# A change to a kernel

A Trainium2 kernel in raw Bass. Each change is traced through the code before it is run; then its result is given, and at the end why.

## The inputs

From the reference program:

~~~python
kernel_name = 'mk_dlrm_tower_d1_rec_r8_6bf48a'
~~~

The reference program's inputs, by name, type and shape:

~~~text
dense_ctx: float32 [512, 16]
ids: int32 [512, 39]
tbl_0: float32 [12500, 16]
tbl_1: float32 [1000, 16]
tbl_2: float32 [125000, 16]
tbl_3: float32 [1000, 16]
tbl_4: float32 [125000, 16]
tbl_5: float32 [12500, 16]
tbl_6: float32 [1000, 16]
tbl_7: float32 [125000, 16]
tbl_8: float32 [12500, 16]
tbl_9: float32 [1000, 16]
tbl_10: float32 [12500, 16]
tbl_11: float32 [125000, 16]
tbl_12: float32 [125000, 16]
tbl_13: float32 [125000, 16]
tbl_14: float32 [1250, 16]
tbl_15: float32 [1000, 16]
tbl_16: float32 [125000, 16]
tbl_17: float32 [1000, 16]
tbl_18: float32 [1250, 16]
tbl_19: float32 [12500, 16]
tbl_20: float32 [125000, 16]
tbl_21: float32 [12500, 16]
tbl_22: float32 [125000, 16]
tbl_23: float32 [125000, 16]
tbl_24: float32 [1000, 16]
tbl_25: float32 [1000, 16]
tbl_26: float32 [125000, 16]
tbl_27: float32 [1000, 16]
tbl_28: float32 [1250, 16]
tbl_29: float32 [125000, 16]
tbl_30: float32 [12500, 16]
tbl_31: float32 [125000, 16]
tbl_32: float32 [12500, 16]
tbl_33: float32 [12500, 16]
tbl_34: float32 [12500, 16]
tbl_35: float32 [125000, 16]
tbl_36: float32 [12500, 16]
tbl_37: float32 [12500, 16]
tbl_38: float32 [1000, 16]
W_top1: float32 [400, 512]
b_top1: float32 [512]
W_top2: float32 [512, 256]
b_top2: float32 [256]
W_top3: float32 [256, 1]
L0_rec_W0: float32 [128, 1521]
L0_rec_b0: float32 [128]
L0_rec_W1: float32 [128, 4992]
L0_rec_b1: float32 [128]
L0_rec_W2: float32 [128, 4992]
L0_rec_b2: float32 [128]
~~~

## The kernel

This version passes the check below. Lines that stand in the diff are not repeated here, as marked.

~~~python
import concourse.bass as bass
from concourse import mybir
from contextlib import ExitStack
FP32 = mybir.dt.float32
FP32R = mybir.dt.float32r
INT32 = mybir.dt.int32
ALU = mybir.AluOpType
ACT = mybir.ActivationFunctionType
AX = mybir.AxisListType
B, F, D, H, CTX = 512, 39, 16, 128, 16
TOP1, TOP2 = 512, 256
BLOCK_B, MACRO_B, TILE_B = 128, 32, 8
BLOCKS = B // BLOCK_B
MACROS = BLOCK_B // MACRO_B
TILES = MACRO_B // TILE_B
COLS = MACRO_B * D
SHIFTS = (F + 1) // 2
STACK = 3
ROWS = STACK * F
GROUPS = -(-SHIFTS // STACK)
SHIFT = [[k + GROUPS * i for i in range(STACK)] for k in range(GROUPS)]
GROUP_ROWS = [F * sum(s < SHIFTS for s in SHIFT[k]) for k in range(GROUPS)]
XX_ROWS = ROWS + GROUPS - 1
Z_RING = 3
QUADS = 10
# ... lines 26 to 34 stand in the diff
S_Z1 = 1
# ... lines 36 to 42 stand in the diff
C1 = TOP1 // 128
C2 = TOP2 // 128
W1_PARTS = 3
TILES_BLOCK = MACROS * TILES
CHAIN_TILE = 20
A_TILE = 5
SUM_TILE = 3
def need(engine, sem, value):
    if isinstance(value, int) and value <= 0:
        return
    engine.wait_ge(sem, value)
def build(nc, table, ids, base_d, eye_d, w0_d, w1_d, w2_d, b1_d, cols_d, wt1_d, wt2_d, ctx_d, out):
    with ExitStack() as ctx:
        def sb(name, shape, dt=FP32):
            return ctx.enter_context(nc.sbuf_tensor(name, shape, dt))
        def bank(name):
            return ctx.enter_context(nc.psum_tensor(name, [128, 512], FP32))
        def sem(name):
            return ctx.enter_context(nc.semaphore(name))
        row_of = sb("row_of", [ROWS, MACROS * BLOCKS * GATHERS], INT32)
        base = sb("base", [ROWS, MACROS * BLOCKS * GATHERS], INT32)
# ... lines 64 to 70 stand in the diff
        w2 = sb("w2", [H, F, H])
        g_all = sb("g_all", [H, GJ, BLOCK_B])
        w1_raw = g_all[:, 0:F, :].rearrange("k j h -> k (j h)")
        b1 = sb("b1", [128, H])
        cols = sb("cols", [128, C1 + 2 * C2 + 2])
        b2d = sb("b2d", [128, 1])
        wt1 = sb("wt1", [128, 3, TOP1])
        wt1c = sb("wt1c", [CTX, TOP1])
        wt2 = sb("wt2", [128, C1, TOP2])
        ctxt = sb("ctxt", [CTX, B])
        fac_a = sb("fac_a", [ROWS, 2, COLS])
# ... lines 82 to 87 stand in the diff
        x0t = sb("x0t", [128, 2, TILES, GJ])
        bd = sb("bd", [128, 2, TILES, TILE_B, GJ])
        start = sb("start", [128, 2, 3, H])
        prod = sb("prod", [128, 2, 4, 4 * H])
        parts = sb("parts", [128, 2, 8, H])
        chain = parts[:, :, 0:4, :]
        prod_sum = parts[:, :, 4:8, :].rearrange("p t a h -> p t (a h)")
        x2t = sb("x2t", [128, 2, H])
        z1 = sb("z1", [H, B])
        z2 = sb("z2", [H, BLOCK_B])
        z3 = sb("z3", [H, BLOCK_B])
        h1 = sb("h1", [128, C1, BLOCK_B])
        h2 = sb("h2", [128, C2, BLOCK_B])
        y = sb("y", [1, B])
        bt1 = [cols[:, c:c + 1] for c in range(C1)]
        bt2 = [cols[:, C1 + c:C1 + c + 1] for c in range(C2)]
        wt3 = [cols[:, C1 + C2 + c:C1 + C2 + c + 1] for c in range(C2)]
        b0 = cols[:, C1 + 2 * C2:C1 + 2 * C2 + 1]
        b2 = cols[:, C1 + 2 * C2 + 1:C1 + 2 * C2 + 2]
        p_u = [bank(f"p_u{i}") for i in range(RING)]
        p_x1 = bank("p_x1")
        p_g = bank("p_g")
        p_tower = bank("p_tower")
        idx_in = sem("idx_in")
        eye_in = sem("eye_in")
        w0_in = sem("w0_in")
        w1_in = [sem(f"w1_in{i}") for i in range(W1_PARTS)]
        w2_in = sem("w2_in")
        b1_in = sem("b1_in")
        cols_in = sem("cols_in")
# ... lines 118 to 123 stand in the diff
        w1l_made = sem("w1l_made")
        b2d_made = sem("b2d_made")
        x0_in = sem("x0_in")
        xx_in = sem("xx_in")
        xt_full = sem("xt_full")
        x0t_made = sem("x0t_made")
        a_in = [sem("a_in0"), sem("a_in1")]
        b_in = [sem(f"b_in{k}") for k in range(GROUPS)]
        z0_made = sem("z0_made")
        l0_added = sem("l0_added")
        x1f_made = sem("x1f_made")
        x1h_made = sem("x1h_made")
        x1l_made = sem("x1l_made")
        z1_made = sem("z1_made")
        bd_cleared = sem("bd_cleared")
        bd_in = [sem("bd_in0"), sem("bd_in1")]
        u_full = sem("u_full")
        a_scaled = sem("a_scaled")
        chained = sem("chained")
        summed = sem("summed")
        x2_made = sem("x2_made")
        g_full = sem("g_full")
        g_kept = sem("g_kept")
        z3_full = sem("z3_full")
        z3_made = sem("z3_made")
        h1_full = sem("h1_full")
        h1_made = sem("h1_made")
        h2_full = sem("h2_full")
        h2_made = sem("h2_made")
        y_full = sem("y_full")
        y_made = sem("y_made")
        stored = sem("stored")
        block = ctx.enter_context(nc.Block())
        def over_blocks(body):
            for n in range(BLOCKS):
# ... lines 159 to 185 stand in the diff
                                 ).then_inc(bd_in[par], 16)
            def body(n, has_prev, has_next):
                for m in range(MACROS):
                    M = n * MACROS + m
# ... lines 190 to 229 stand in the diff
                    p, m, t = tt % 2, tt // TILES, tt % TILES
                    pool.wait_ge(a_scaled, A_TILE * T + 3)
                    need(pool, x2_made, T - 1)
                    nc.gpsimd.tensor_tensor(out=prod_sum[:, p, :], in0=prod[:, p, 0, :], in1=prod[:, p, 1, :],
                                            op=ALU.add).then_inc(summed, 1)
                    for i in (2, 3):
                        pool.wait_ge(a_scaled, A_TILE * T + 2 + i)
# ... lines 237 to 259 stand in the diff
                nc.scalar.activation(x0t[:, par, :, 0:F],
# ... lines 261 to 273 stand in the diff
                act.wait_ge(g_full, T + 1)
                nc.scalar.activation(g_all[:, :, TILE_B * tt:TILE_B * (tt + 1)],
                                     p_g[:, 0:TILE_B * GJ].rearrange("h (b j) -> h j b", j=GJ),
                                     ACT.Copy).then_inc(g_kept, 1)
            def scale_quad(T, tt, q):
                p, par, t = tt % 2, (tt // TILES) % 2, tt % TILES
                act.wait_ge(u_full, QUADS * T + q + 1)
                if q == 0:
                    need(act, chained, CHAIN_TILE * (T - 2) + 4)
                    dst = start[:, p].rearrange("p a h -> p (a h)")
                else:
                    need(act, summed, SUM_TILE * (T - 2) + 3)
                    dst = prod[:, p, q // 2 - 1, :]
                u = p_u[(QUADS * tt + q) % RING]
                for i, j in enumerate(QUAD_J[q]):
                    last = nc.scalar.activation(dst[:, i * H:(i + 1) * H], u[:, i * H:(i + 1) * H], ACT.Copy,
                                                scale=x0t[:, par, t, j:j + 1])
                last.then_inc(a_scaled, 1)
            def tower_z(n):
                act.wait_ge(g_kept, TILES_BLOCK * (n + 1))
                nc.scalar.activation(z2[:], g_all[:, F, :], ACT.Copy).then_inc(z3_made, 1)
                act.wait_ge(z3_full, n + 1)
                nc.scalar.activation(z3[:], p_tower[:, 0:BLOCK_B], ACT.Identity, bias=b2d[:]).then_inc(z3_made, 1)
            def tower_h1(n, p_h1):
                act.wait_ge(h1_full, n + 1)
                for c in range(C1):
                    nc.scalar.activation(h1[:, c, :], p_h1[:, c * BLOCK_B:(c + 1) * BLOCK_B], ACT.Relu,
                                         bias=bt1[c]).then_inc(h1_made, 1)
            def tower_h2(n):
                act.wait_ge(h2_full, n + 1)
                for c in range(C2):
                    nc.scalar.activation(h2[:, c, :], p_tower[:, c * BLOCK_B:(c + 1) * BLOCK_B], ACT.Relu,
# ... lines 306 to 325 stand in the diff
                            if tt == 2:
                                need(act, z3_made, 2 * n)
                            keep_g(T - 2, (tt - 2) % TILES_BLOCK)
                        if has_prev and m == 0:
                            if s == S_Z3_OUT:
                                tower_z(n - 1)
                            if s == S_H1:
                                tower_h1(n - 1, p_tower)
                            if s == S_H2:
                                tower_h2(n - 1)
                            if s == S_Y:
# ... lines 337 to 355 stand in the diff
                keep_g(TILES_BLOCK * n + tt, tt)
            tower_z(n)
            tower_h1(n, p_u[0])
            tower_h2(n)
# ... lines 360 to 379 stand in the diff
            def chain_quad(T, tt, q):
                p, par, t = tt % 2, (tt // TILES) % 2, tt % TILES
                k = q // 2
                dve.wait_ge(u_full, QUADS * T + q + 1)
                if k == 0:
                    dve.wait_ge(a_scaled, A_TILE * T + 1)
                    need(dve, x2_made, T - 1)
                u = p_u[(QUADS * tt + q) % RING]
                for i, j in enumerate(QUAD_J[q]):
                    if k == 0:
                        add = b1[:] if i == 0 else start[:, p, i - 1, :]
                    else:
                        add = chain[:, p, i, :]
                        dve.wait_ge(chained, CHAIN_TILE * T + 4 * (k - 1) + i + 1)
                    nc.vector.scalar_tensor_tensor(
                        out=chain[:, p, i, :], in0=u[:, i * H:(i + 1) * H], scalar=x0t[:, par, t, j:j + 1],
                        in1=add, op0=ALU.mult, op1=ALU.add).then_inc(chained, 1)
            def fold_x2(T, p):
                dve.wait_ge(chained, CHAIN_TILE * (T + 1))
                dve.wait_ge(summed, SUM_TILE * (T + 1))
                need(dve, g_full, T - 1)
                nc.vector.tensor_reduce(out=x2t[:, p, :], in_=parts[:, p].rearrange("p a h -> p h a"),
                                        op=ALU.add, axis=AX.X).then_inc(x2_made, 1)
            def body(n, has_prev, has_next):
# ... lines 404 to 458 stand in the diff
                T0, q0 = divmod(QUADS * T + q - RING, QUADS)
                if T0 < 0:
                    return
                if q0 % 2 == 0:
                    pe.wait_ge(a_scaled, A_TILE * T0 + q0 // 2 + 1)
                else:
                    pe.wait_ge(chained, CHAIN_TILE * T0 + 4 * (q0 // 2 + 1))
            def quad(T, tt, q):
                par, t = (tt // TILES) % 2, tt % TILES
# ... lines 468 to 473 stand in the diff
                wl = w1l[:, js[0] * H:(js[-1] + 1) * H]
                nc.tensor.matmul(u, xh, wh, start=True, stop=False)
                nc.tensor.matmul(u, xh, wl, start=False, stop=False)
                nc.tensor.matmul(u, xl, wh, start=False, stop=True).then_inc(u_full, 1)
# ... lines 478 to 484 stand in the diff
            def tower_z3(n, j0, j1):
                if j0 == 0:
                    pe.wait_ge(g_kept, TILES_BLOCK * (n + 1))
                    pe.wait_ge(w2_in, 16)
                for j in range(j0, j1):
                    last = nc.tensor.matmul(p_tower[:, 0:BLOCK_B], w2[:, j, :], g_all[:, j, :],
                                            start=(j == 0), stop=(j == F - 1))
# ... lines 492 to 498 stand in the diff
                    nc.tensor.matmul(o, wt1[:, 0, h], z1[:, bass.ds(BLOCK_B * n, BLOCK_B)], start=(c == 0), stop=False)
                    nc.tensor.matmul(o, wt1c[:, h], ctxt[:, bass.ds(BLOCK_B * n, BLOCK_B)], start=False, stop=False)
            def tower_1_late(n, p_h1):
                pe.wait_ge(z3_made, 2 * (n + 1))
                for c in range(C1):
                    o, h = p_h1[:, c * BLOCK_B:(c + 1) * BLOCK_B], slice(c * 128, (c + 1) * 128)
                    nc.tensor.matmul(o, wt1[:, 1, h], z2[:], start=False, stop=False)
                    last = nc.tensor.matmul(o, wt1[:, 2, h], z3[:], start=False, stop=(c == C1 - 1))
                last.then_inc(h1_full, 1)
            def tower_2(n):
                for i in range(C1):
                    pe.wait_ge(h1_made, C1 * n + i + 1)
                    for c in range(C2):
                        last = nc.tensor.matmul(p_tower[:, c * BLOCK_B:(c + 1) * BLOCK_B], wt2[:, i, c * 128:(c + 1) * 128],
                                                h1[:, i, :], start=(i == 0 and c == 0),
                                                stop=(i == C1 - 1 and c == C2 - 1))
                last.then_inc(h2_full, 1)
            def tower_3(n):
                pe.wait_ge(h2_made, C2 * (n + 1))
                for i in range(C2):
# ... lines 519 to 538 stand in the diff
                            mm = (tt - 2) // TILES
                            layer2(T - 2, (tt - 2) % TILES_BLOCK, n * (MACROS // 2) + mm // 2, mm % 2)
                        if has_prev and m == 0:
                            if S_Z3 <= s < S_Z3_OUT:
                                tower_z3(n - 1, S_Z3_STEP * (s - S_Z3), min(F, S_Z3_STEP * (s - S_Z3 + 1)))
                            if s == S_H1:
                                pe.wait_ge(z3_made, 2 * n)
                                tower_1_early(n - 1, p_tower)
                                tower_1_late(n - 1, p_tower)
                            if s == S_H2:
                                pe.wait_ge(h1_made, C1 * n)
                                tower_2(n - 1)
# ... lines 551 to 562 stand in the diff
            pair = MACROS * BLOCKS // 2 - 1
            layer2(T - 1, TILES_BLOCK - 2, pair, 1)
            bank_free(T + 1, 0)
            tower_1_early(n, p_u[0])
            layer2(T, TILES_BLOCK - 1, pair, 1)
            tower_z3(n, 0, F)
            tower_1_late(n, p_u[0])
            tower_2(n)
            tower_3(n)
def kernel(**inputs):
    import numpy as np
    import concourse.bacc as bacc
    from concourse.bass_utils import run_bass_kernel_spmd
    x = {k: np.asarray(v) for k, v in inputs.items()}
    f32 = np.float32
    w0 = x["L0_rec_W0"].reshape(H, F, F)
    w0ab = np.zeros((STACK, F, 2, GROUPS, H), f32)
    for k in range(GROUPS):
        for i in range(STACK):
            a, b = (np.arange(F) - GROUPS * i) % F, (np.arange(F) + k) % F
            if SHIFT[k][i] < SHIFTS:
                w0ab[i, :, 0, k] = w0[:, a, b].T
            if 0 < SHIFT[k][i] < SHIFTS:
                w0ab[i, :, 1, k] = w0[:, b, a].T
    w0ab = w0ab.reshape(ROWS, 2 * GROUPS * H)
    w_j = {n: x[f"L0_rec_W{n}"].reshape(H, F, H).transpose(2, 1, 0).reshape(H, F * H) for n in (1, 2)}
    cols = np.concatenate([x["b_top1"].reshape(C1, 128).T, x["b_top2"].reshape(C2, 128).T,
                           x["W_top3"].reshape(C2, 128).T, x["L0_rec_b0"][:, None], x["L0_rec_b2"][:, None]], axis=1)
    sizes = [x[f"tbl_{f}"].shape[0] for f in range(F)]
    samples = np.pad(x["ids"].reshape(-1, MACRO_B, F), ((0, 0), (0, STACK * GATHERS - MACRO_B), (0, 0)))
    ids = samples.reshape(-1, STACK, GATHERS, F).transpose(1, 3, 0, 2).reshape(ROWS, -1)
    first_row = np.concatenate([[0], np.cumsum(sizes)[:-1]]).astype(np.int32)
    base = np.broadcast_to(np.tile(first_row, STACK)[:, None], ids.shape)
    arrays = {
        "table": np.concatenate([x[f"tbl_{f}"] for f in range(F)]),
        "ids": ids, "base": base,
        "eye": np.eye(2 * F, dtype=f32),
        "w0ab": w0ab, "w1": w_j[1], "w2": w_j[2],
        "b1": np.broadcast_to(x["L0_rec_b1"], (128, H)),
        "cols": cols, "wt1": x["W_top1"], "wt2": x["W_top2"], "ctx": x["dense_ctx"].T,
    }
    arrays = {k + "_in": np.ascontiguousarray(v) for k, v in arrays.items()}
    nc = bacc.Bacc("TRN2", target_bir_lowering=False, num_devices=1)
    def declare(name, a):
        return nc.dram_tensor(name, a.shape, mybir.dt.from_np(a.dtype), kind="ExternalInput").ap()
    args = [declare(name, a) for name, a in arrays.items()]
    out = nc.dram_tensor("out", (B, 1), FP32, kind="ExternalOutput").ap()
    build(nc, *args, out)
    result = run_bass_kernel_spmd(nc, [arrays], core_ids=[0])
    return result.results[0]["out"]
~~~

## The check

Each version is built for the chip and then run in the instruction-level simulator with its race detector on. The run must end, and the outputs must be finite and agree with the reference within bounds. A version can fail by a data race, a semaphore race, a deadlock, NaN or inf, wrong values, a read of memory that it has not written, or a refusal by the build. The simulator fills memory that was never written with NaN and refuses most reads of bytes that still belong to an earlier tile. The race detector takes semaphore waits and drains, with what follows from them, as order. Queue order serves between TensorE's matmuls and transposes, except in the row-tile case below; on another engine it does not order a compute instruction's write after an earlier compute instruction's read, whatever the distance. It also counts as data races, when nothing orders them, two engines on one PSUM bank and 32-partition quadrant, reads included; two matmuls from different row tiles of one tiling mode into one bank and quadrant; and two Pool instructions in which different Q7 cores both read or both write the same 16 partitions, the cores being counted from each operand's start partition. A wait on an engine's compute instruction covers its earlier compute instructions. Most reads of SBUF or PSUM bytes last written under another tensor's name are refused, padding included.

## Change 1, to the kernel above

~~~diff
--- before.py
+++ after.py
@@ -26,9 +26,19 @@
 GATHERS = -(-MACRO_B // STACK)
 GATHER_ROWS = [F * sum(c * GATHERS + g < MACRO_B for c in range(STACK)) for g in range(GATHERS)]
 STAGE_COLS = [D * min(GATHERS, MACRO_B - c * GATHERS) for c in range(STACK)]
-G_BATCH = [range(8, GATHERS), range(0, 3), range(3, 6), range(6, 8)]
-G_AHEAD = [2, 3, 3, 3]
 EMBS = 4
+FIRST_PARTS = [range(0, 3), range(3, 6), range(6, 8), range(8, GATHERS)]
+FIRST_G = [[(-((c - TILE_B * t) // STACK), -((c - TILE_B * (t + 1)) // STACK)) for c in range(STACK)]
+           for t in range(TILES)]
+FIRST_SAMPLES = [min(GATHERS, MACRO_B - c * GATHERS) for c in range(STACK)]
+REP_COLS = XX_ROWS
+F_X0, F_X0_OUT, F_PICK, F_PICK_OUT, F_XT_OUT, F_LAYER0, F_X1 = 0, 1, 3, 4, 5, 8, 9
+F_S_COLUMNS, F_S_XT = 31, 32
+F_S_PAIR = [30, 31, 32, 34, 35, 36, 37]
+F_S_ADD = [33, 34, 35, 36, 37, 38, 39]
+F_S_X1, F_S_Z1 = 39, 31
+GATHER_ORDER = [(M, g) for M in range(2, MACROS * BLOCKS) for g in range(GATHERS)]
+GATHER_QUOTA = [4] * 4 + [4, 4, 3, 3] + [3, 3, 3, 2] * (MACROS * BLOCKS - 2)
 S_COLUMNS = 2
 S_PAIR = [1 + 9 * k // 2 for k in range(GROUPS)]
 S_ADD = [s + 6 for s in S_PAIR]
@@ -36,7 +46,7 @@
 Q_X2 = 7
 Q_LAYER2 = 4
 S_Z3, S_Z3_STEP, S_Z3_OUT, S_H1, S_H2, S_Y = 15, 5, 23, 26, 31, 35
-QUAD_J = [list(range(36, 39))] + [list(range(4 * q, 4 * q + 4)) for q in range(9)]
+QUAD_J = [list(range(36, 39))] + [list(range(4 * q, 4 * q + 4)) for q in reversed(range(9))]
 SLOTS = TILES * QUADS
 RING = 5
 GJ = F + 1
@@ -64,7 +74,10 @@
         idx_all = sb("idx_all", [ROWS, MACROS * BLOCKS * GATHERS], INT32)
         emb = sb("emb", [ROWS, EMBS, GATHERS * D])
         xx = sb("xx", [XX_ROWS, 2, COLS])
-        eye = sb("eye", [2 * F, 2 * F])
+        eye = sb("eye", [ROWS, ROWS])
+        rep = sb("rep", [F, REP_COLS])
+        rep_a = sb("rep_a", [F, ROWS])
+        first_x0 = sb("first_x0", [F, COLS])
         w0 = sb("w0", [ROWS, GROUPS * H])
         w1h = sb("w1h", [H, F * H], FP32R)
         w1l = sb("w1l", [H, F * H], FP32R)
@@ -82,6 +95,7 @@
         fac_b = sb("fac_b", [ROWS, GROUPS, COLS])
         w0_parts = fac_b[:].rearrange("p k c -> p (k c)")[:, 0:2 * GROUPS * H].rearrange("p (a h) -> p a h", a=2)
         z0 = sb("z0", [ROWS, Z_RING, COLS])
+        first_z0 = z0[:].rearrange("p r c -> p (r c)")[:, 0:GROUPS * 128].rearrange("p (k c) -> p k c", c=128)
         x1f = sb("x1f", [H, COLS])
         x1h = sb("x1h", [H, 2, COLS], FP32R)
         x1l = sb("x1l", [H, 2, COLS], FP32R)
@@ -118,6 +132,23 @@
         tower_in = sem("tower_in")
         idx_made = sem("idx_made")
         gathered = [sem(f"gathered{i}") for i in range(EMBS)]
+        first_in = [sem(f"first_in{t}") for t in range(TILES)]
+        eye_cleared = sem("eye_cleared")
+        rep_in = sem("rep_in")
+        rep_a_made = sem("rep_a_made")
+        f_x0_full = sem("f_x0_full")
+        f_x0_made = sem("f_x0_made")
+        f_a_full = sem("f_a_full")
+        f_b_full = sem("f_b_full")
+        f_a_made = sem("f_a_made")
+        f_xt_full = sem("f_xt_full")
+        f_xt_made = sem("f_xt_made")
+        f_z_made = sem("f_z_made")
+        f_l0_full = sem("f_l0_full")
+        f_x1f_made = sem("f_x1f_made")
+        f_x1h_made = sem("f_x1h_made")
+        f_x1l_made = sem("f_x1l_made")
+        f_bd_in = sem("f_bd_in")
         ones_set = sem("ones_set")
         w0_summed = sem("w0_summed")
         w1h_made = sem("w1h_made")
@@ -159,27 +190,33 @@
                 body(n, n > 0, n < BLOCKS - 1)
         @block.sync
         def _(sp):
-            def spread(M, par, first=False):
+            def spread(M, par):
                 e = M % EMBS
-                sp.wait_ge(gathered[e], 16 * GATHERS * (M // EMBS + 1))
+                sp.wait_ge(gathered[e], 16 * GATHERS * (M // EMBS + (e > 0)))
                 at = 0
                 for c in range(STACK):
                     sp.dma_start(xx[0:F, par, at:at + STAGE_COLS[c]],
                                  emb[c * F:(c + 1) * F, e, 0:STAGE_COLS[c]]).then_inc(x0_in, 16)
                     at += STAGE_COLS[c]
-                sp.wait_ge(x0_in, 16 * STACK * (M + 1))
+                sp.wait_ge(x0_in, 16 * STACK * M)
                 for row in range(F, XX_ROWS, F):
                     rows = min(F, XX_ROWS - row)
                     sp.dma_start(xx[row:row + rows, par, :], xx[0:rows, par, :]).then_inc(xx_in, 16)
-                sp.wait_ge(xx_in, 16 * STACK * (M + 1))
+                sp.wait_ge(xx_in, 16 * STACK * M)
+                if M == 2:
+                    sp.wait_ge(f_z_made, 2 * TILES)
                 for i in range(STACK):
                     row = -GROUPS * i % F
                     sp.dma_start(fac_a[i * F:(i + 1) * F, par, :], xx[row:row + F, par, :]).then_inc(a_in[par], 16)
-                if first:
+                if M == 1:
                     sp.wait_ge(w0_summed, 1)
                 for k in range(GROUPS):
-                    need(sp, z0_made, GROUPS * (M - 1) + k + 1)
+                    need(sp, z0_made, GROUPS * (M - 2) + k + 1 if M > 1 else 0)
                     sp.dma_start(fac_b[0:GROUP_ROWS[k], k, :], xx[k:k + GROUP_ROWS[k], par, :]).then_inc(b_in[k], 16)
+            def place_first_bd(t, done):
+                for b in range(TILE_B):
+                    sp.dma_start(bd[b * D:(b + 1) * D, 0, t:t + 2, b, :], x0t[b * D:(b + 1) * D, 0, t:t + 2, :]
+                                 ).then_inc(done, 16)
             def place_bd(par):
                 for b in range(TILE_B):
                     sp.dma_start(bd[b * D:(b + 1) * D, par, :, b, :], x0t[b * D:(b + 1) * D, par, :, :]
@@ -190,40 +227,45 @@
                     if has_next or m < MACROS - 2:
                         spread(M + 2, m % 2)
                     elif m < MACROS - 1:
-                        sp.wait_ge(z0_made, GROUPS * (M + 2))
+                        sp.wait_ge(z0_made, GROUPS * (M + 1))
                     if has_next or m < MACROS - 1:
                         need(sp, g_full, TILES * M)
                         place_bd((m + 1) % 2)
             sp.dma_start(row_of[:], ids).then_inc(idx_in, 16)
             sp.dma_start(base[:], base_d).then_inc(idx_in, 16)
-            sp.dma_start(eye[:], eye_d).then_inc(eye_in, 16)
             sp.dma_start(fac_b[:].rearrange("p k c -> p (k c)")[:, 0:2 * GROUPS * H], w0_d).then_inc(w0_in, 16)
+            sp.dma_start(cols[:], cols_d).then_inc(cols_in, 16)
+            sp.dma_start(b1[:], b1_d).then_inc(b1_in, 16)
+            sp.wait_ge(first_in[0], 16 * len(FIRST_PARTS[0]))
             step = F * H // W1_PARTS
             for i in range(W1_PARTS):
-                sp.dma_start(w1_raw[:, i * step:(i + 1) * step], w1_d[:, i * step:(i + 1) * step]).then_inc(w1_in[i], 16)
-            sp.dma_start(cols[:], cols_d).then_inc(cols_in, 16)
-            sp.dma_start(b1[:], b1_d).then_inc(b1_in, 16)
-            spread(0, 0, first=True)
+                c = slice((W1_PARTS - 1 - i) * step, (W1_PARTS - i) * step)
+                sp.dma_start(w1_raw[:, c], w1_d[:, c]).then_inc(w1_in[i], 16)
+            sp.wait_ge(bd_cleared, 1)
+            sp.wait_ge(f_xt_made, 2)
+            place_first_bd(0, f_bd_in)
             spread(1, 1)
-            sp.wait_ge(x0t_made, 1)
-            sp.wait_ge(bd_cleared, 1)
-            place_bd(0)
+            sp.wait_ge(f_xt_made, TILES)
+            place_first_bd(2, bd_in[0])
             sp.dma_start(w2[:].rearrange("k j h -> k (j h)"), w2_d).then_inc(w2_in, 16)
             sp.dma_start(wt1[:], wt1_d[0:3 * 128, :].rearrange("(c p) n -> p c n", p=128)).then_inc(tower_in, 16)
             sp.dma_start(wt1c[:], wt1_d[3 * 128:3 * 128 + CTX, :]).then_inc(tower_in, 16)
             sp.dma_start(wt2[:], wt2_d.rearrange("(c p) n -> p c n", p=128)).then_inc(tower_in, 16)
-            sp.dma_start(ctxt[:], ctx_d).then_inc(tower_in, 16)
+            for c in range(STACK):
+                n, at = FIRST_SAMPLES[c], GATHERS * c
+                sp.dma_start(ctxt[:, c:MACRO_B:STACK], ctx_d[:, at:at + n], allow_slow_non_contiguous=True).then_inc(tower_in, 16)
+            sp.dma_start(ctxt[:, MACRO_B:B], ctx_d[:, MACRO_B:B]).then_inc(tower_in, 16)
             over_blocks(body)
             sp.wait_ge(y_made, BLOCKS)
             sp.dma_start(out.rearrange("b a -> a b"), y[:]).then_inc(stored, 16)
             sp.wait_ge(stored, 16)
         @block.gpsimd
         def _(pool):
-            def gather(M, g):
+            def gather(M, g, landed):
                 rows, e, at = GATHER_ROWS[g], M % EMBS, GATHERS * M + g
                 nc.gpsimd.indirect_dma_start(
                     out=emb[0:rows, e, g * D:(g + 1) * D], out_offset=None, in_=table,
-                    in_offset=bass.IndirectOffsetOnAxis(ap=idx_all[0:rows, at:at + 1], axis=0)).then_inc(gathered[e], 16)
+                    in_offset=bass.IndirectOffsetOnAxis(ap=idx_all[0:rows, at:at + 1], axis=0)).then_inc(landed, 16)
             def body(n, has_prev, has_next):
                 for tt in range(TILES_BLOCK):
                     T = n * TILES_BLOCK + tt
@@ -237,23 +279,43 @@
                         pool.wait_ge(summed, SUM_TILE * T + i - 1)
                         nc.gpsimd.tensor_tensor(out=prod_sum[:, p, :], in0=prod_sum[:, p, :], in1=prod[:, p, i, :],
                                                 op=ALU.add).then_inc(summed, 1)
-                    gathers = G_BATCH[t] if has_next or m < MACROS - G_AHEAD[t] else ()
-                    M = n * MACROS + m + G_AHEAD[t]
-                    if 0 in gathers:
-                        need(pool, x0_in, 16 * STACK * (M - EMBS + 1))
-                    for g in gathers:
-                        gather(M, g)
+                    at = sum(GATHER_QUOTA[:T])
+                    for M, g in GATHER_ORDER[at:at + GATHER_QUOTA[T]]:
+                        if g == 0 and M == EMBS:
+                            pool.wait_ge(f_x0_full, TILES)
+                        elif g == 0:
+                            need(pool, x0_in, 16 * STACK * (M - EMBS))
+                        gather(M, g, gathered[M % EMBS])
             pool.wait_ge(idx_made, 1)
-            for M in (0, 1):
-                for g in range(GATHERS):
-                    gather(M, g)
-            for g in range(8):
-                gather(2, g)
+            for t in range(TILES):
+                for g in FIRST_PARTS[t]:
+                    gather(0, g, first_in[t])
+            for g in range(GATHERS):
+                gather(1, g, gathered[1])
             over_blocks(body)
         @block.scalar
         def _(act):
+            def first_columns(t):
+                act.wait_ge(f_x0_full, t + 1)
+                nc.scalar.activation(first_x0[:, t * 128:(t + 1) * 128], p_x1[0:F, t * 128:(t + 1) * 128],
+                                     ACT.Copy).then_inc(f_x0_made, 1)
+            def first_factor(t):
+                act.wait_ge(f_a_full, t + 1)
+                nc.scalar.activation(fac_a[:, 0, t * 128:(t + 1) * 128], p_x1[0:ROWS, t * 128:(t + 1) * 128],
+                                     ACT.Copy).then_inc(f_a_made, 1)
+            def first_x0t(t):
+                act.wait_ge(f_xt_full, t + 1)
+                nc.scalar.activation(x0t[:, 0, t, 0:F], p_x1[:, t * 128:t * 128 + F], ACT.Copy).then_inc(f_xt_made, 1)
+            def first_x1(t):
+                c = slice(t * 128, (t + 1) * 128)
+                act.wait_ge(f_l0_full, t + 1)
+                nc.scalar.activation(x1f[:, c], p_x1[:, c], ACT.Identity, bias=b0).then_inc(f_x1f_made, 1)
+                act.wait_ge(f_x1f_made, t + 1)
+                nc.scalar.activation(x1h[:, 0, c], x1f[:, c], ACT.Copy).then_inc(f_x1h_made, 1)
             def evac_x0t(M, pair, par):
-                act.wait_ge(xt_full, M + 1)
+                act.wait_ge(xt_full, M)
+                if M == 2:
+                    act.wait_ge(f_bd_in, 16 * TILE_B)
                 need(act, chained, CHAIN_TILE * TILES * (M - 1))
                 need(act, a_scaled, A_TILE * TILES * (M - 1))
                 need(act, bd_in[par], 16 * TILE_B * pair)
@@ -261,13 +323,17 @@
                                      p_x1[:, 0:TILES * 2 * F].rearrange("p (t j) -> p t j", j=2 * F)[:, :, 0:F],
                                      ACT.Copy).then_inc(x0t_made, 1)
             def evac_x1(M):
-                act.wait_ge(l0_added, GROUPS * (M + 1))
-                need(act, z1_made, M)
-                need(act, x1l_made, M)
-                need(act, x1h_made, M)
+                act.wait_ge(l0_added, GROUPS * M)
+                act.wait_ge(z1_made, M)
+                if M == 1:
+                    act.wait_ge(f_x1l_made, TILES)
+                    act.wait_ge(f_x1h_made, TILES)
+                else:
+                    act.wait_ge(x1l_made, M - 1)
+                    act.wait_ge(x1h_made, M - 1)
                 nc.scalar.activation(x1f[:], p_x1[:], ACT.Identity, bias=b0).then_inc(x1f_made, 1)
             def make_x1h(M, par):
-                act.wait_ge(x1f_made, M + 1)
+                act.wait_ge(x1f_made, M)
                 need(act, u_full, SLOTS * (M - 1))
                 nc.scalar.activation(x1h[:, par, :], x1f[:], ACT.Copy).then_inc(x1h_made, 1)
             def keep_g(T, tt):
@@ -306,20 +372,35 @@
                                          bias=bt2[c]).then_inc(h2_made, 1)
             def tower_y(n):
                 act.wait_ge(y_full, n + 1)
-                nc.scalar.activation(y[0:1, bass.ds(BLOCK_B * n, BLOCK_B)], p_tower[0:1, 0:BLOCK_B],
+                at = 0
+                if n == 0:
+                    for c in range(STACK):
+                        nc.scalar.activation(y[0:1, at:at + FIRST_SAMPLES[c]], p_tower[0:1, c:MACRO_B:STACK], ACT.Copy)
+                        at += FIRST_SAMPLES[c]
+                nc.scalar.activation(y[0:1, BLOCK_B * n + at:BLOCK_B * (n + 1)], p_tower[0:1, at:BLOCK_B],
                                      ACT.Copy).then_inc(y_made, 1)
             def body(n, has_prev, has_next):
                 for m in range(MACROS):
                     M = n * MACROS + m
                     prepares = has_next or m < MACROS - 1
-                    act.wait_ge(x0t_made, M + 1)
+                    if M > 0:
+                        act.wait_ge(x0t_made, M)
                     for s in range(SLOTS):
                         tt = m * TILES + s // QUADS
                         q = s % QUADS
                         T = n * TILES_BLOCK + tt
-                        if prepares and s == S_COLUMNS:
+                        if M == 0 and tt < TILES - 1:
+                            if q == F_X0_OUT:
+                                first_columns(tt + 1)
+                            if q == F_PICK_OUT:
+                                first_factor(tt + 1)
+                            if q == F_XT_OUT:
+                                first_x0t(tt + 1)
+                            if q == F_X1:
+                                first_x1(tt + 1)
+                        if prepares and s == (F_S_XT if M == 0 else S_COLUMNS):
                             evac_x0t(M + 1, n * (MACROS // 2) + (m + 1) // 2, (m + 1) % 2)
-                        if prepares and s == S_ADD[-1]:
+                        if prepares and s == (F_S_X1 if M == 0 else S_ADD[-1]):
                             evac_x1(M + 1)
                             make_x1h(M + 1, (m + 1) % 2)
                         if q == Q_LAYER2 and (has_prev or tt > 1):
@@ -337,19 +418,31 @@
                                 tower_y(n - 1)
                         if q % 2 == 0:
                             scale_quad(T, tt, q)
-            step = F * H // W1_PARTS
-            for i in range(W1_PARTS):
+            def high_half(i):
+                c = slice((W1_PARTS - 1 - i) * F * H // W1_PARTS, (W1_PARTS - i) * F * H // W1_PARTS)
                 act.wait_ge(w1_in[i], 16)
-                nc.scalar.activation(w1h[:, i * step:(i + 1) * step], w1_raw[:, i * step:(i + 1) * step],
-                                     ACT.Copy).then_inc(w1h_made, 1)
+                nc.scalar.activation(w1h[:, c], w1_raw[:, c], ACT.Copy).then_inc(w1h_made, 1)
+            act.wait_ge(eye_cleared, 1)
+            act.dma_start(eye[0:2 * F, 0:2 * F], eye_d).then_inc(eye_in, 16)
+            act.dma_start(eye[2 * F:ROWS, 2 * F:ROWS], eye_d[0:F, 0:F]).then_inc(eye_in, 16)
+            for at in range(0, REP_COLS, F):
+                n = min(F, REP_COLS - at)
+                act.dma_start(rep[:, at:at + n], eye_d[0:F, 0:n]).then_inc(rep_in, 16)
+            act.wait_ge(rep_in, 16 * -(-REP_COLS // F))
+            for i in range(STACK):
+                at = -GROUPS * i % F
+                nc.scalar.activation(rep_a[:, i * F:(i + 1) * F], rep[:, at:at + F], ACT.Copy).then_inc(rep_a_made, 1)
             act.wait_ge(cols_in, 16)
             nc.scalar.mul(b2d[:], b2, float(D)).then_inc(b2d_made, 1)
             act.wait_ge(b2d_made, 1)
             act.wait_ge(ones_set, 1)
-            evac_x0t(0, 0, 0)
-            evac_x1(0)
-            make_x1h(0, 0)
-            act.wait_ge(w1l_made, W1_PARTS)
+            first_columns(0)
+            first_factor(0)
+            first_x0t(0)
+            high_half(0)
+            high_half(1)
+            first_x1(0)
+            high_half(2)
             over_blocks(body)
             n = BLOCKS - 1
             for tt in (TILES_BLOCK - 2, TILES_BLOCK - 1):
@@ -360,20 +453,41 @@
             tower_y(n)
         @block.vector
         def _(dve):
+            def first_products(t):
+                c = slice(t * 128, (t + 1) * 128)
+                dve.wait_ge(f_a_made, t + 1)
+                need(dve, f_l0_full, t)
+                for bank, ks in ((p_g, range(0, 4)), (p_tower, range(4, GROUPS))):
+                    n = len(ks)
+                    dve.wait_ge(f_b_full, 2 * t + (2 if ks[0] else 1))
+                    nc.vector.tensor_tensor(out=first_z0[:, ks[0]:ks[0] + n, :],
+                                            in0=bank[0:ROWS, 0:n * 128].rearrange("p (k c) -> p k c", c=128),
+                                            in1=fac_a[:, 0:1, c].to_broadcast([ROWS, n, 128]),
+                                            op=ALU.mult).then_inc(f_z_made, 1)
+            def first_x1l(t):
+                c = slice(t * 128, (t + 1) * 128)
+                dve.wait_ge(f_x1h_made, t + 1)
+                nc.vector.tensor_tensor(out=x1l[:, 0, c], in0=x1f[:, c], in1=x1h[:, 0, c].bitcast(FP32),
+                                        op=ALU.subtract).then_inc(f_x1l_made, 1)
             def product(M, pair, par, k):
                 rows = GROUP_ROWS[k]
-                dve.wait_ge(a_in[par], 16 * STACK * (pair + 1))
-                dve.wait_ge(b_in[k], 16 * (M + 1))
-                need(dve, l0_added, GROUPS * M + max(k - Z_RING + 1, 0))
+                dve.wait_ge(a_in[par], 16 * STACK * (pair + par))
+                dve.wait_ge(b_in[k], 16 * M)
+                if M == 1:
+                    dve.wait_ge(f_l0_full, TILES)
+                need(dve, l0_added, GROUPS * (M - 1) + max(k - Z_RING + 1, 0))
                 nc.vector.tensor_tensor(out=z0[0:rows, k % Z_RING, :], in0=fac_b[0:rows, k, :], in1=fac_a[0:rows, par, :],
                                         op=ALU.mult).then_inc(z0_made, 1)
             def make_x1l(M, par):
-                dve.wait_ge(x1h_made, M + 1)
+                dve.wait_ge(x1h_made, M)
                 need(dve, u_full, SLOTS * (M - 1))
                 nc.vector.tensor_tensor(out=x1l[:, par, :], in0=x1f[:], in1=x1h[:, par, :].bitcast(FP32),
                                         op=ALU.subtract).then_inc(x1l_made, 1)
             def sum_z1(M):
-                dve.wait_ge(x1f_made, M + 1)
+                if M == 0:
+                    dve.wait_ge(f_x1f_made, TILES)
+                else:
+                    dve.wait_ge(x1f_made, M)
                 nc.vector.tensor_reduce(out=z1[:, bass.ds(M * MACRO_B, MACRO_B)],
                                         in_=x1f[:].rearrange("h (b d) -> h b d", d=D),
                                         op=ALU.add, axis=AX.X).then_inc(z1_made, 1)
@@ -404,55 +518,104 @@
                 for m in range(MACROS):
                     M = n * MACROS + m
                     prepares = has_next or m < MACROS - 1
-                    dve.wait_ge(x0t_made, M + 1)
+                    if M > 0:
+                        dve.wait_ge(x0t_made, M)
+                    pairs = F_S_PAIR if M == 0 else S_PAIR
                     for s in range(SLOTS):
                         tt = m * TILES + s // QUADS
                         q = s % QUADS
                         T = n * TILES_BLOCK + tt
                         if q == Q_X2 and (has_prev or tt > 0):
                             fold_x2(T - 1, (tt + 1) % 2)
-                        if s == S_Z1:
+                        if M == 0 and q == 0:
+                            dve.wait_ge(f_xt_made, tt + 1)
+                        if s == (F_S_Z1 if M == 0 else S_Z1):
                             sum_z1(M)
+                        if M == 0 and 0 < tt and q == 0:
+                            first_x1l(tt)
+                        if M == 0 and tt < TILES - 1 and q == F_XT_OUT:
+                            first_products(tt + 1)
                         for k in range(GROUPS):
-                            if prepares and s == S_PAIR[k]:
+                            if prepares and s == pairs[k]:
                                 product(M + 1, n * (MACROS // 2) + (m + 1) // 2, (m + 1) % 2, k)
-                        if prepares and s == S_ADD[-1] + 1:
+                        if prepares and M > 0 and s == S_ADD[-1] + 1:
                             make_x1l(M + 1, (m + 1) % 2)
                         if q % 2 == 1:
                             chain_quad(T, tt, q)
+                        if M == 0 and s == F_S_X1:
+                            make_x1l(M + 1, (m + 1) % 2)
+            def low_half(i):
+                c = slice((W1_PARTS - 1 - i) * F * H // W1_PARTS, (W1_PARTS - i) * F * H // W1_PARTS)
+                dve.wait_ge(w1h_made, i + 1)
+                nc.vector.tensor_tensor(out=w1l[:, c], in0=w1_raw[:, c], in1=w1h[:, c].bitcast(FP32),
+                                        op=ALU.subtract).then_inc(w1l_made, 1)
+            nc.vector.memset(eye[:], 0.0).then_inc(eye_cleared, 1)
             dve.wait_ge(idx_in, 32)
             nc.vector.tensor_tensor(out=idx_all[:], in0=row_of[:], in1=base[:], op=ALU.add).then_inc(idx_made, 1)
+            nc.vector.memset(x0t[:], 1.0).then_inc(ones_set, 1)
             nc.vector.memset(bd[:], 0.0).then_inc(bd_cleared, 1)
-            nc.vector.memset(x0t[:], 1.0).then_inc(ones_set, 1)
             dve.wait_ge(w0_in, 16)
             nc.vector.tensor_tensor(out=w0[:], in0=w0_parts[:, 0], in1=w0_parts[:, 1], op=ALU.add).then_inc(w0_summed, 1)
-            step = F * H // W1_PARTS
-            for i in range(W1_PARTS):
-                dve.wait_ge(w1h_made, i + 1)
-                nc.vector.tensor_tensor(out=w1l[:, i * step:(i + 1) * step], in0=w1_raw[:, i * step:(i + 1) * step],
-                                        in1=w1h[:, i * step:(i + 1) * step].bitcast(FP32),
-                                        op=ALU.subtract).then_inc(w1l_made, 1)
+            first_products(0)
+            low_half(0)
+            first_x1l(0)
+            low_half(1)
+            low_half(2)
             dve.wait_ge(b1_in, 16)
-            for k in range(GROUPS):
-                product(0, 0, 0, k)
-            make_x1l(0, 0)
             over_blocks(body)
             T = TILES_BLOCK * BLOCKS - 1
             fold_x2(T, T % 2)
         @block.tensor
         def _(pe):
+            def first_x0_rows(t):
+                for i in range(t + 1):
+                    pe.wait_ge(first_in[i], 16 * len(FIRST_PARTS[i]))
+                need(pe, f_x1f_made, t)
+                o = p_x1[0:F, t * 128:(t + 1) * 128].rearrange("p (s d) -> p s d", d=D)
+                for c in range(STACK):
+                    g0, g1 = FIRST_G[t][c][0], min(FIRST_G[t][c][1], FIRST_SAMPLES[c])
+                    s0 = STACK * g0 + c - TILE_B * t
+                    last = nc.tensor.matmul(o[:, s0:TILE_B:STACK, :], eye[:, c * F:(c + 1) * F],
+                                            emb[:, 0, g0 * D:g1 * D].rearrange("p (g d) -> p g d", d=D),
+                                            start=True, stop=True)
+                last.then_inc(f_x0_full, 1)
+            def first_factors(t):
+                x0 = first_x0[:, t * 128:(t + 1) * 128]
+                pe.wait_ge(f_x0_made, t + 1)
+                need(pe, f_z_made, 2 * t)
+                nc.tensor.matmul(p_x1[0:ROWS, t * 128:(t + 1) * 128], rep_a[:], x0,
+                                 start=True, stop=True).then_inc(f_a_full, 1)
+                for k in range(GROUPS):
+                    o = p_g[0:ROWS, k * 128:(k + 1) * 128] if k < 4 else p_tower[0:ROWS, (k - 4) * 128:(k - 3) * 128]
+                    last = nc.tensor.matmul(o, rep[:, k:k + ROWS], x0, start=True, stop=True)
+                    if k in (3, GROUPS - 1):
+                        last.then_inc(f_b_full, 1)
+                pe.wait_ge(f_a_made, t + 1)
+                nc.tensor.transpose(p_x1[:, t * 128:t * 128 + F], x0, eye[0:F, 0:F]).then_inc(f_xt_full, 1)
+            def first_layer0(t):
+                pe.wait_ge(f_xt_made, t + 1)
+                for k in range(GROUPS):
+                    if k in (0, 4):
+                        pe.wait_ge(f_z_made, 2 * t + (2 if k else 1))
+                    rows = GROUP_ROWS[k]
+                    last = nc.tensor.matmul(p_x1[:, t * 128:(t + 1) * 128], w0[0:rows, k * H:(k + 1) * H],
+                                            first_z0[0:rows, k, :], start=(k == 0), stop=(k == GROUPS - 1))
+                last.then_inc(f_l0_full, 1)
             def columns_on_partitions(M, par):
-                pe.wait_ge(xx_in, 16 * STACK * (M + 1))
-                need(pe, x1f_made, M)
+                pe.wait_ge(xx_in, 16 * STACK * M)
+                if M == 1:
+                    pe.wait_ge(f_x1f_made, TILES)
+                else:
+                    pe.wait_ge(x1f_made, M - 1)
                 for t in range(TILES):
                     last = nc.tensor.transpose(p_x1[:, t * 2 * F:(t + 1) * 2 * F],
-                                               xx[0:2 * F, par, t * 128:(t + 1) * 128], eye[:])
+                                               xx[0:2 * F, par, t * 128:(t + 1) * 128], eye[0:2 * F, 0:2 * F])
                 last.then_inc(xt_full, 1)
             def add_group(M, k):
                 rows = GROUP_ROWS[k]
                 if k == 0:
-                    pe.wait_ge(x0t_made, M + 1)
-                pe.wait_ge(z0_made, GROUPS * M + k + 1)
+                    pe.wait_ge(x0t_made, M)
+                pe.wait_ge(z0_made, GROUPS * (M - 1) + k + 1)
                 nc.tensor.matmul(p_x1[:], w0[0:rows, k * H:(k + 1) * H], z0[0:rows, k % Z_RING, :],
                                  start=(k == 0), stop=(k == GROUPS - 1)).then_inc(l0_added, 1)
             def bank_free(T, q):
@@ -468,6 +631,8 @@
                 bank_free(T, q)
                 js = QUAD_J[q]
                 u = p_u[(QUADS * tt + q) % RING][:, 0:len(js) * H]
+                if T == 0:
+                    pe.wait_ge(w1l_made, W1_PARTS - js[0] * W1_PARTS // F)
                 xh = x1h[:, par, t * 128:(t + 1) * 128]
                 xl = x1l[:, par, t * 128:(t + 1) * 128]
                 wh = w1h[:, js[0] * H:(js[-1] + 1) * H]
@@ -478,7 +643,11 @@
             def layer2(T, tt, pair, par):
                 t, p = tt % TILES, tt % 2
                 pe.wait_ge(x2_made, T + 1)
-                pe.wait_ge(bd_in[par], 16 * TILE_B * (pair + 1))
+                if T < 2:
+                    pe.wait_ge(f_bd_in, 16 * TILE_B)
+                    pe.wait_ge(f_z_made, 2 * TILES)
+                else:
+                    pe.wait_ge(bd_in[par], 16 * TILE_B * (pair + 1))
                 need(pe, g_kept, T)
                 nc.tensor.matmul(p_g[:, 0:TILE_B * GJ], x2t[:, p, :], bd[:, par, t].rearrange("p b j -> p (b j)"),
                                  start=True, stop=True).then_inc(g_full, 1)
@@ -492,7 +661,7 @@
                 if j1 == F:
                     last.then_inc(z3_full, 1)
             def tower_1_early(n, p_h1):
-                pe.wait_ge(tower_in, 64)
+                pe.wait_ge(tower_in, 16 * (4 + STACK))
                 pe.wait_ge(z1_made, MACROS * (n + 1))
                 for c in range(C1):
                     o, h = p_h1[:, c * BLOCK_B:(c + 1) * BLOCK_B], slice(c * 128, (c + 1) * 128)
@@ -519,20 +688,31 @@
                     last = nc.tensor.matmul(p_tower[0:1, 0:BLOCK_B], wt3[i], h2[:, i, :], start=(i == 0), stop=(i == C2 - 1))
                 last.then_inc(y_full, 1)
             def prepare(M, par, s):
-                if s == S_COLUMNS:
+                if s == (F_S_COLUMNS if M == 1 else S_COLUMNS):
                     columns_on_partitions(M, par)
                 for k in range(GROUPS):
-                    if s == S_ADD[k]:
+                    if s == (F_S_ADD if M == 1 else S_ADD)[k]:
                         add_group(M, k)
             def body(n, has_prev, has_next):
                 for m in range(MACROS):
                     M = n * MACROS + m
-                    pe.wait_ge(x1h_made, M + 1)
-                    pe.wait_ge(x1l_made, M + 1)
+                    if M > 0:
+                        pe.wait_ge(x1h_made, M)
+                        pe.wait_ge(x1l_made, M)
                     for s in range(SLOTS):
                         tt = m * TILES + s // QUADS
                         q = s % QUADS
                         T = n * TILES_BLOCK + tt
+                        if M == 0 and q == 0:
+                            pe.wait_ge(f_x1h_made, tt + 1)
+                            pe.wait_ge(f_x1l_made, tt + 1)
+                        if M == 0 and tt < TILES - 1:
+                            if q == F_X0:
+                                first_x0_rows(tt + 1)
+                            if q == F_PICK:
+                                first_factors(tt + 1)
+                            if q == F_LAYER0:
+                                first_layer0(tt + 1)
                         if has_next or m < MACROS - 1:
                             prepare(M + 1, (m + 1) % 2, s)
                         if q == Q_LAYER2 and (has_prev or tt > 1):
@@ -551,12 +731,13 @@
                             if s == S_Y:
                                 tower_3(n - 1)
                         quad(T, tt, q)
-            pe.wait_ge(eye_in, 16)
+            pe.wait_ge(eye_in, 32)
+            pe.wait_ge(rep_in, 16 * -(-REP_COLS // F))
+            first_x0_rows(0)
+            pe.wait_ge(rep_a_made, STACK)
+            first_factors(0)
             pe.wait_ge(w0_summed, 1)
-            columns_on_partitions(0, 0)
-            for k in range(GROUPS):
-                add_group(0, k)
-            pe.wait_ge(w1l_made, W1_PARTS)
+            first_layer0(0)
             over_blocks(body)
             n = BLOCKS - 1
             T = TILES_BLOCK * BLOCKS - 1
~~~

### Trace

1. Hunks in order.
 - Constants: `G_BATCH`/`G_AHEAD` go. `FIRST_PARTS`, `FIRST_G`, `FIRST_SAMPLES`, the `F_*` slots, `GATHER_ORDER` and `GATHER_QUOTA` come. `QUAD_J` is reversed after quad 0.
 - SBUF: `eye` grows to [117,117]; `rep`, `rep_a`, `first_x0` are new; `first_z0` is a view of `z0`.
 - Semaphores: `first_in[4]`, `eye_cleared`, `rep_in`, `rep_a_made` and the `f_*` set.
 - sync: `spread` counts shift by one macro, w1 parts load in reverse, `place_first_bd` is new, `ctxt` is permuted.
 - gpsimd: gathers of macro 0 increment `first_in[t]`; later gathers follow a quota.
 - scalar: `first_columns`, `first_factor`, `first_x0t`, `first_x1`, `high_half`, split `tower_y`, DMAs of `eye` and `rep`.
 - vector: `first_products`, `first_x1l`, `low_half`, memset of `eye`.
 - tensor: `first_x0_rows`, `first_factors`, `first_layer0`, new waits in `quad`, `layer2` and `body`. Banks touched are `p_x1`, `p_g`, `p_tower`.

2. Constants by hand. GROUPS=7, ROWS=117, GATHERS=11, XX_ROWS=123, COLS=512. `FIRST_SAMPLES` = 11, 11, 10. `FIRST_G`: t=0 (0,3),(0,3),(0,2); t=1 (3,6),(3,5),(2,5); t=2 (6,8),(5,8),(5,8); t=3 (8,11),(8,11),(8,10). Each tile sums to 8 samples. Start positions s0 are 0,1,2; then 1,2,0; then 2,0,1; then 0,1,2, so every position of `o[:, s0:TILE_B:STACK, :]` is filled once. Position 3g+c holds sample 11c+g.

3. Does the permutation return? `ctxt[:, c:MACRO_B:STACK]` takes columns 11c onwards, with 11, 11 and 10 entries. `y[0:1, at:at + FIRST_SAMPLES[c]]` reads `p_tower[0:1, c:MACRO_B:STACK]`, at = 0, 11, 22, and ends at 32. The remaining copy covers 32:128. The order is undone.

4. Space. The named SBUF tensors add up to about 190 KiB per partition, with growth near 3.1 KiB, against about 208 KiB usable. It fits.

5. `QUAD_J` reversed with `pe.wait_ge(w1l_made, W1_PARTS - js[0] * W1_PARTS // F)`: js[0]=36, 32, 28 give 1, and the first loaded part covers j 26 to 38. js[0]=24, 20, 16 give 2, covering from 13. js[0]=12 and below give 3. Every quad has its weights.

6. Bank use of `p_x1` in the first macro. PE writes x0 rows; ACT copies after `f_x0_full`; `first_factors` waits `f_x0_made`; the transpose waits `f_a_made`; `first_layer0` waits `f_xt_made`; the next `first_x0_rows` has `need(pe, f_x1f_made, t)`. Each turn between PE and ACT is ordered. `p_g` and `p_tower` are rewritten only after `need(pe, f_z_made, 2 * t)`, and DVE reads `p_g` at count 2t+1 while PE writes the other bank.

7. Does `layer2(0)` deadlock or collide in `p_g`? At tt=2, q=4, PE waits `f_z_made` 8. The last products come from DVE at tt=2, q=5, before `chain_quad` 5. They need `first_factors(3)`, issued by PE at q=3, and `f_l0_full` 3, from tt=1, q=8. DVE reaches q=5 after chain quads 1 and 3, both issued by PE before q=4. ACT's `first_factor(3)` stands at q=4, ahead of its own `scale_quad` 4. No cycle.

8. Shared buffers. `product` at M=1 waits `f_l0_full` 4 before writing `z0`, which `first_z0` aliases under the same name. `fac_a` parity 0 is rewritten by SP only after `f_z_made` 8. `fac_b` waits `w0_summed`. For slot 0 at M=4, the gather waits `f_x0_full` 4, and `spread` expects 176*(1+0), which fits since macro 0 counted elsewhere. `x1f` is rewritten at macro 1 after `z1_made` 1 and `f_x1l_made` 4.

9. bd and x0t. `place_first_bd(0)` waits `bd_cleared` and `f_xt_made` 2; it reads tiles 0:2 while `first_x0t(2)` writes tile 2, which is disjoint. `layer2` for T<2 waits `f_bd_in` 128, later tiles wait `bd_in[0]` 128. These close.

10. New operands of `first_x0_rows`: `eye[:, c * F:(c + 1) * F]` is [117,39], and the moving operand is `emb[:, 0, g0 * D:g1 * D]`, all 117 partitions. `eye` is fully defined: memset, then two blocks, waited with `eye_in` 32. Who writes every byte of `emb`? Only `gather`: `out=emb[0:rows, e, g * D:(g + 1) * D]` with `rows = GATHER_ROWS[g]`.

11. `GATHER_ROWS`: for g=0..9, 2*11+g < 32 holds, so 117 rows. For g=10, 10 and 21 are below 32, but 32 < 32 is false, so 78 rows. Hence `emb[78:117, 0, 160:176]` is written by no gather of macro 0. The later gather of macro 4 at g=10 also has 78 rows. The vector memsets are `eye`, `x0t` and `bd`; none covers `emb`, and Pool starts directly with gathers.

12. Is that region read? At t=3, c=0 has g range 8..11, so the matmul streams `emb[0:117, 0, 128:176]`, which includes g=10 on partitions 78 to 116. c=1 does likewise; c=2 stops at 10. The earlier path read `emb[c * F:(c + 1) * F, e, 0:STAGE_COLS[c]]` with 160 columns for c=2, so it never touched those bytes. The eye rows for them are zero for c=0 and c=1, but a matmul contracts over all 117 partitions, and 0 times NaN is NaN.

13. Consequence. All 39 rows of `p_x1` at positions of g=10 (samples 10 and 21, stored at 30 and 31) become NaN. `first_columns(3)` copies them to `first_x0`, and `rep`, `rep_a` and the transpose spread them into `fac_a`, the products and `x0t`. The outputs for the tile follow. This holds on every schedule, since no instruction ever writes the region.

14. Weighing. Ordering, banks, space and the permutation close. The fault is the full-height moving operand over the short eleventh gather. Its root is unwritten SBUF. As the simulator fills such bytes with NaN instead of refusing them (refusal being stated for bytes of an earlier tile), the forecast is that NaN appears in the t=3 matmul; a report as an unwritten read is the nearest alternative.

Verdict before the run: it produces NaN or inf (chance of passing: 4 in 100).

### Result

The version read memory that it had not written, or went out of bounds.

~~~text
RuntimeError: Attempt to read data for sbuf tensor emb (id: 9) accessed memory that's partially uninitialized
~~~

## Trying a fix

Steps 11 and 12 found this fault. The tensor `emb` in the message is the moving operand of `first_x0_rows(3)`: for c=0 and c=1, columns 128:176 take in the eleventh gather, which leaves partitions 78 to 116 unwritten. A repair has to stop at `GATHER_ROWS[g1 - 1]` rows in both operands.

~~~diff
--- before.py
+++ after.py
@@ -576,6 +576,7 @@
                     g0, g1 = FIRST_G[t][c][0], min(FIRST_G[t][c][1], FIRST_SAMPLES[c])
                     s0 = STACK * g0 + c - TILE_B * t
-                    last = nc.tensor.matmul(o[:, s0:TILE_B:STACK, :], eye[:, c * F:(c + 1) * F],
-                                            emb[:, 0, g0 * D:g1 * D].rearrange("p (g d) -> p g d", d=D),
+                    rows = GATHER_ROWS[g1 - 1]
+                    last = nc.tensor.matmul(o[:, s0:TILE_B:STACK, :], eye[0:rows, c * F:(c + 1) * F],
+                                            emb[0:rows, 0, g0 * D:g1 * D].rearrange("p (g d) -> p g d", d=D),
                                             start=True, stop=True)
                 last.then_inc(f_x0_full, 1)
~~~

`GATHER_ROWS` never rises with g, so its value at g1 - 1 bounds every gather in the range. At t=3, c=0 and c=1 contract over 78 rows, which still hold their blocks 0:39 and 39:78; c=2 ends at g=9 and keeps 117. The dropped `eye` rows are zero there. No count or space changes, and operands still start at partition 0. The remaining risk is a second fault in the long new prologue that this read stopped from showing. Chance of passing: 79 in 100.

The patched version passed the check.

The pass confirms that the short read was the only fault the check met. The patched version was not run on a chip. The patch cures the fault: it adds no wait and gives up no overlap. One wording is too strong, that a repair "has to stop at `GATHER_ROWS[g1 - 1]` rows": at `t` = 3, any height up to 78 that holds the block would do, so 39 rows suffice for `c` = 0.

## Why change 1 failed

The rule comes from the check: a matmul's read of memory that the version has not written fails, whatever the other operand multiplies it by. Before the change `emb` was read only by the copies in `spread`, block by block. Their widths in `STAGE_COLS` end at column 160 for the third block, so the hole was never read.

On a chip (not run) stale finite words times zero would add nothing, while NaN or inf bits would put NaN into samples 10 and 21. From there NaN would reach all eight samples of the tile, because `layer2` contracts `x2t` over all of them against the zeros of `bd`. The printed code does not fix what those bytes hold, so harm is unclear.

The trace in hindsight. The place was right, but the outcome named was not: step 14 forecast that "NaN appears in the t=3 matmul", while the simulator refused the read of `emb`. Its reason, that "the simulator fills such bytes with NaN instead of refusing them", does not hold for this read. The NaN in `p_x1` of step 13, carried on to `first_x0`, was therefore never reached.

Steps 10 to 12 decided it, and their numbers for the rows and the gather ranges recount. The pass of the patched version supports steps 3, 5, 7, 8 and 9, on order, banks and permutation, since it keeps those lines. No deciding step rested on left-out lines.

To carry over. When a change makes a matmul contract over all partitions of a buffer filled by gathers of unequal height, compare the operand's rows with the shortest gather inside its column range. Zeros in the other operand do not make unwritten bytes readable.
